# A change to a kernel

A Trainium2 kernel in raw Bass. Each change is traced through the code before it is run; then its result is given, and at the end why.

## The inputs

From the reference program:

~~~python
kernel_name = 'mk_conv_seq_d2_conv_nhwc256_r2_77eefb'
~~~

The reference program's inputs, by name, type and shape:

~~~text
x: float32 [2, 128, 128, 128]
L0_conv_n1_g: float32 [128]
L0_conv_n1_b: float32 [128]
L0_conv_n2_g: float32 [128]
L0_conv_n2_b: float32 [128]
L0_conv_w1: float32 [2, 8, 16, 16]
L0_conv_b1: float32 [2, 8, 16]
L0_conv_w2: float32 [2, 8, 16, 16]
L0_conv_b2: float32 [2, 8, 16]
L0_conv_mw1: float32 [128, 512]
L0_conv_mb1: float32 [512]
L0_conv_mw2: float32 [512, 128]
L0_conv_mb2: float32 [128]
L1_conv_n1_g: float32 [128]
L1_conv_n1_b: float32 [128]
L1_conv_n2_g: float32 [128]
L1_conv_n2_b: float32 [128]
L1_conv_w1: float32 [2, 8, 16, 16]
L1_conv_b1: float32 [2, 8, 16]
L1_conv_w2: float32 [2, 8, 16, 16]
L1_conv_b2: float32 [2, 8, 16]
L1_conv_mw1: float32 [128, 512]
L1_conv_mb1: float32 [512]
L1_conv_mw2: float32 [512, 128]
L1_conv_mb2: float32 [128]
~~~

## The kernel

This version passes the check below. Parts that the changes do not touch are left out, as marked.

~~~python
from contextlib import ExitStack
import numpy as np
import concourse.bass as bass
from concourse import mybir
F32 = mybir.dt.float32
F32R = mybir.dt.float32r
I32 = mybir.dt.int32
ALU = mybir.AluOpType
ACT = mybir.ActivationFunctionType
P = 128
IMAGES, LAYERS = 2, 2
H = W = C = 128
HALF = C // 2
BLOCK = 16
BLOCKS = HALF // BLOCK
LATENT = 4 * C
CHUNKS = LATENT // P
KWS = W // 2
ROWS = 4
TILES = H // ROWS
TOK = ROWS * W
GROUP = 4
CGROUPS = C // GROUP
BATCHES = KWS // GROUP
UNITS = 2 * BATCHES + 2
LN_EPS = 1e-5
LAM = 0.01
DC = float(np.sqrt(H * W))
MAGIC = float(0x5F3759DF - 2 ** 22 - 2 ** 30)
STEPS = [(layer, image) for layer in range(LAYERS) for image in range(IMAGES)]
LAG = 2
PRO_ACT = (7, 6, 6, 3)
CONSTS = 7 * P + 2 * BLOCKS
PAIRS = TILES // 2
EVEN = KWS + 1
PB = 8
R_DVE = 8
R_POOL0 = TILES - R_DVE
Z_DVE0 = TILES - sum(PRO_ACT)
SPEC_IN = 16 * 4
RAW_IN = MLP_IN = 16 * 2
Y_CREDIT = 2
def row_of():
    h = np.arange(P)
    h[:HALF], h[HALF] = np.arange(1, HALF + 1), 0
    return h
# ... lines 47 to 70 left out
    def __init__(self, eng, sem):
        self.eng, self.sem, self.base, self.trip, self.n = eng, sem, 0, None, 0
    def add(self, ins):
        ins.then_inc(self.sem, 1)
        self.n += 1
    def settle(self):
        at = self.base + self.n
        self.eng.wait_ge(self.sem, at if self.trip is None else self.trip * self.per + at)
    def enter(self, trip, per, first):
        self.base, self.n, self.trip, self.per = self.base + self.n - first * per, 0, trip, per
    def leave(self, end):
        assert self.n == self.per, self.n
        self.base, self.n, self.trip = self.base + end * self.per, 0, None
def afno(nc, x, consts, params, out):
    ctx = ExitStack()
    with ctx:
        top = [(nc.sbuf_base + 63) // 64 * 64]
        def at(name, shape, offset, dtype=F32):
            return nc.alloc_sbuf_tensor_at(name, shape, dtype, offset=offset)
        def size(shape):
            return int(np.prod(shape[1:])) * 4
        def sb(name, shape, dtype=F32):
            offset = top[0]
            top[0] = (offset + size(shape) + 31) // 32 * 32
            return at(name, shape, offset, dtype)
        def sem(name):
            return ctx.enter_context(nc.semaphore(name))
        resid = sb("resid", [P, H, C])
        zbuf_at = top[0]
        zbuf = sb("zbuf", [P, H, C])
# ... lines 101 to 104 left out
        FW, FH, IH, DE, DO, IDENT, REVERSE = (cst[:, i * P:(i + 1) * P] for i in range(7))
# ... lines 106 to 115 left out
        gain2, beta2, mb1 = columns[:, 0:1], columns[:, 1:2], columns[:, 2:]
        mb1f = sb("mb1f", [P, CHUNKS])
# ... lines 118 to 126 left out
        mw1raw = at("mw1raw", [P, LATENT], xout_at + size([P, ROWS, C]))
# ... lines 128 to 142 left out
        htl = at("htl", [P, 2, TOK], o, F32R); o += size(htl.shape)
        gel = at("gel", [P, 2, CHUNKS, TOK], o); o += size(gel.shape)
        mw1h = at("mw1h", [P, LATENT], o, F32R); o += size(mw1h.shape)
        mw1l = at("mw1l", [P, LATENT], o, F32R); o += size(mw1l.shape)
        mw2 = at("mw2", [P, CHUNKS, C], o); o += size(mw2.shape)
        mb2rep = at("mb2rep", [P, C], o); o += size(mb2rep.shape)
        assert o <= spec_end
# ... lines 150 to 155 left out
        ps = ctx.enter_context(nc.psum_tensor("ps", [P, 8, 512], F32))
        between = nc.dram_tensor("between", [IMAGES, H, W, C], F32).ap()
# ... lines 158 to 161 left out
        st_pro, z_dve, z_act, gz_done, r_done, r_dve = (
            sem(n) for n in ("st_pro", "z_dve", "z_act", "gz_done", "r_done", "r_dve"))
        s1_mm, a_act, a_dve = (sem(n) for n in ("s1_mm", "a_act", "a_dve"))
        s2_mm, m1_mm, m2_mm = sem("s2_mm"), sem("m1_mm"), sem("m2_mm")
        g_out, e_out, u_out, o_out, v_out, y_done = sem("g_out"), sem("e_out"), sem("u_out"), sem("o_out"), sem("v_out"), sem("y_done")
        t_edge, x_mm = sem("t_edge"), sem("x_mm")
        ih_mm, v_act, v_dve = sem("ih_mm"), sem("v_act"), sem("v_dve")
        mlp_w, mlp_b_mm, mlp_b = sem("mlp_w"), sem("mlp_b_mm"), sem("mlp_b")
        iw_mm, h2_done, rs_done = sem("iw_mm"), sem("h2_done"), sem("rs_done")
        hn_done, t_mm, hi_out, lo_out = sem("hn_done"), sem("t_mm"), sem("hi_out"), sem("lo_out")
        f1_mm, gelu_out, f2_mm, y_out, x_out, mb2_done = (
# ... lines 173 to 176 left out
        dve_own = sem("dve_own")
        source = [x[0], x[1], between[0], between[1]]
        target = [between[0], between[1], out[0], out[1]]
        def tile_of(j, r):
            t = 2 * j + r // 2
            return t * -1 + (TILES - 1) if r % 2 else t
        def rows(dram, h0, n):
            return dram[bass.ds(h0, n), :, :].rearrange("h w c -> w h c")
        def transfers(sp, dram, tile, j, r, done, row0, store):
            last = isinstance(j, int) and 4 * j + r == TILES - 1
            h0 = tile_of(j, r) * ROWS + (1 if r % 2 == 0 or last else 0)
            whole = [(rows(dram, h0, ROWS - last), tile[:, 1:] if last else tile, done)]
            if last:
                whole.append((rows(dram, 0, 1), tile[:, 0:1], row0))
            for far, near, signal in whole:
                sp.dma_start(far if store else near, near if store else far).then_inc(signal, 16)
        block = ctx.enter_context(nc.Block())
        def inverse_std(dve, chain, m2, v, y, t):
            chain.add(dve.tensor_scalar(v, m2, -0.5 / C, -0.5 * LN_EPS, ALU.mult, ALU.add))
            chain.settle()
            chain.add(dve.tensor_scalar(y.bitcast(I32), v.bitcast(I32), -0.5, MAGIC, ALU.mult, ALU.add))
            for _ in range(3):
                chain.settle()
                chain.add(dve.tensor_tensor(t, y, y, ALU.mult))
                chain.settle()
                chain.add(dve.tensor_tensor(t, t, v, ALU.mult))
                chain.settle()
                chain.add(dve.scalar_tensor_tensor(y, t, 1.5, y, ALU.add, ALU.mult))
            chain.settle()
        def spectrum_of(n):
            return n if isinstance(n, int) and n < 2 else n - 2
        def place(c):
            return c % HALF, c // HALF
        def evict_a(copy, q, cg, r):
            dst = spec[:, :, :, bass.ds(GROUP * cg, GROUP), q].rearrange("p k r c -> p (k r) c")
            return copy(dst, ps[:, 2 + r].rearrange("p (i k) -> p k i", i=GROUP))
        def evict_v(copy, cg, r):
            return copy(zbuf[:, :, bass.ds(GROUP * cg, GROUP)], ps[:, r].rearrange("p (i h) -> p h i", i=GROUP))
        @block.sync
        def _(sp):
            def load_spectral(layer):
                p = params[layer]
                sp.dma_start(wraw[:, :, :, :, :], p["blocks"]).then_inc(spec_in, 16)
                sp.dma_start(vectors[:, 0:3, :], p["vectors"]).then_inc(spec_in, 16)
                sp.dma_start(b2rep[:, :, :, :], p["b2"].unsqueeze(0).to_broadcast([P, 2, 2, HALF])).then_inc(spec_in, 16)
                sp.dma_start(betarow[0:1, :], p["n1_b"]).then_inc(spec_in, 16)
            def load_gain(layer):
                sp.dma_start(gain1[:, :], params[layer]["n1_g"].to_broadcast([P, C])).then_inc(gain_in, 16)
            def load_raw(layer):
                sp.dma_start(mw1raw[:, :], params[layer]["mw1"]).then_inc(raw_in, 16)
                sp.dma_start(columns[:, :], params[layer]["columns"]).then_inc(raw_in, 16)
            def load_mlp(layer):
                p = params[layer]
                sp.dma_start(mw2[:, :, :], p["mw2"].rearrange("(m k) c -> k m c", m=CHUNKS)).then_inc(mlp_in, 16)
                sp.dma_start(mb2rep[:, :], p["mb2"].to_broadcast([P, C])).then_inc(mlp_in, 16)
            n = PB * ROWS
# ... lines 233 to 235 left out
            sp.dma_start(resid[:, n:2 * n, :], rows(source[0], n + 1, n)).then_inc(x_in[1], 16)
            sp.dma_start(resid[:, HALF, :], source[0][0]).then_inc(row0_in, 16)
            sp.dma_start(resid[:, HALF + 1:3 * n, :], rows(source[0], HALF + 1, n - 1)).then_inc(x_in[2], 16)
            sp.dma_start(resid[:, 3 * n:, :], rows(source[0], 3 * n, n)).then_inc(x_in[3], 16)
            for s, (layer, _) in enumerate(STEPS):
# ... lines 241 to 246 left out
                load_raw(layer)
                sp.wait_ge(ih_mm, CGROUPS * (s + 1))
                load_mlp(layer)
                if not last and STEPS[s + 1][0] != layer:
                    load_gain(layer + 1)
                    load_spectral(layer + 1)
                def load(j, r):
                    sp.wait_ge(r_done, R_POOL0 + TILES * s + 4 * j + r - 3)
                    transfers(sp, source[s + 1], xnext[:, r], j, r, xn_in[r], row0_in, False)
                def store(j, r):
                    sp.wait_ge(x_out, TILES * s + 4 * j + r + 1)
                    transfers(sp, target[s], xout[:, r % 2], j, r, x_st[r % 2], row0_st, True)
                if not last:
                    for r in range(4):
# ... lines 261 to 278 left out
        def _(pe):
            def dc_bias(n):
                pe.wait_ge(spec_built, n + 1)
                if n:
                    pe.wait_ge(y_out, Y_CREDIT + TILES * IMAGES * n)
                for q in range(2):
                    mm = pe.matmul(ps[:, 7, q:q + 1], w1s[0:HALF, 0, q].rearrange("p r c -> p (r c)"),
                                   beta64[0:HALF, q:q + 1], start=(q == 0), stop=True, skip_group_check=True)
                mm.then_inc(dc_mm, 1)
            def dft_w(s):
                pe.wait_ge(z_dve, Z_DVE0 + TILES * s)
                pe.wait_ge(z_act, sum(PRO_ACT))
                for cg in range(CGROUPS):
                    if cg >= 4:
                        pe.wait_ge(a_dve if cg % 2 else a_act, CGROUPS // 2 * s + (cg - 4) // 2 + 1)
                    for i in range(GROUP):
                        mm = pe.matmul(ps[:, 2 + cg % 4, P * i:P * i + P], zbuf[:, :, GROUP * cg + i], FW,
                                       start=True, stop=True)
                    mm.then_inc(s1_mm, 1)
            def dft_h(s, n):
                g, q = spectrum_of(n), n % 2
                b = g // 2
                if g >= 2:
                    pe.wait_ge(g_out, 2 * BATCHES * s + g - 1)
                for i in range(GROUP):
                    mm = pe.matmul(ps[:, q, P * i:P * i + P],
                                   spec[:, GROUP * b + i, :, :, q].rearrange("p r c -> p (r c)"), FH,
                                   start=True, stop=True)
                mm.then_inc(s2_mm, 1)
            def mix1(s, n):
                g, q = spectrum_of(n), n % 2
                alone = n in (2, 3)
                if not alone:
                    pe.wait_ge(g_out, 2 * BATCHES * s + g + 1)
                if n >= 2:
                    pe.wait_ge(u_out, UNITS * s + n - 1)
                def both(dst, src, w_even, w_odd, start):
                    pe.matmul(dst[:, 0:EVEN], w_even, src[:, 0:EVEN], start=start, stop=True, skip_group_check=True)
                    return pe.matmul(dst[:, EVEN:], w_odd, src[:, EVEN:], start=False, stop=True,
                                     skip_group_check=True)
                even, odd = (w1s[:, i, q].rearrange("p r c -> p (r c)") for i in range(2))
                if alone:
                    dst = ps[:, 2 + q, 0:P].rearrange("p (k j) -> p k j", j=1)
                    mm = both(dst, nyq[HALF:P, q].rearrange("p (k j) -> p k j", j=1), odd[HALF:P], even[HALF:P], True)
                else:
                    dst = ps[:, 2 + q].rearrange("p (k j) -> p k j", j=GROUP)
                    src = gsb[:, q]
                    if g >= 2:
                        mm = both(dst, src, even, odd, True)
                    else:
                        both(dst[:, :, 1:], src[:, :, 1:], even, odd, True)
                        both(dst[:, :, 0:1], src[0:HALF, :, 0:1], even[0:HALF], odd[0:HALF], False)
                        mm = pe.matmul(ps[:, 2 + q, 0:1], IDENT, dcbias[:, q:q + 1], start=False, stop=True,
                                       skip_group_check=True)
                mm.then_inc(m1_mm, 1)
            def mix2(s, n):
                q, kws = n % 2, 1 if n in (2, 3) else GROUP
                pe.wait_ge(o_out, UNITS * s + n + 1)
                if n >= 2:
                    pe.wait_ge(v_out, UNITS * s + n - 1)
                src = osb[:, q].rearrange("p k j -> p (k j)")
                for i in range(kws):
                    mm = pe.matmul(ps[:, 4 + q, P * i:P * i + P], src[:, i:i + (P - 1) * kws + 1:kws],
                                   w2s[:, q].rearrange("p r c -> p (r c)"), start=True, stop=True)
                mm.then_inc(m2_mm, 1)
            def filter_(s):
                pe.wait_ge(a_act, CGROUPS // 2 * (s + 1))
                pe.wait_ge(a_dve, CGROUPS // 2 * (s + 1))
                pe.wait_ge(y_out, Y_CREDIT + TILES * s)
                pe.wait_ge(spec_done, 1 + s // IMAGES)
                dft_h(s, 0)
                dft_h(s, 1)
                mix1(s, 0)
                for n in range(UNITS):
                    if 4 <= n + 2 < UNITS:
                        dft_h(s, n + 2)
                    if n + 1 < UNITS:
                        mix1(s, n + 1)
                    mix2(s, n)
                    if n == 5:
                        edges(s)
            def edges(s):
                pe.wait_ge(t_edge, s + 1)
                for i, m in enumerate((REVERSE, IDENT)):
                    mm = pe.matmul(ps[:, 6, 0:2 * C], m, tedge[:, i].rearrange("p k c -> p (k c)"),
                                   start=(i == 0), stop=(i == 1))
                mm.then_inc(x_mm, 1)
            def idft_h(s):
                pe.wait_ge(y_done, (UNITS + 1) * (s + 1))
                for cg in range(CGROUPS):
                    if cg >= 4:
                        pe.wait_ge(v_dve if cg % 2 else v_act, CGROUPS // 2 * s + (cg - 4) // 2 + 1)
                    for i in range(GROUP):
                        ch, q = place(GROUP * cg + i)
                        mm = pe.matmul(ps[:, cg % 4, P * i:P * i + P],
                                       spec[:, :, :, ch, q].rearrange("p k r -> p (k r)"), IH, start=True, stop=True)
                    mm.then_inc(ih_mm, 1)
            def mlp_bias(s):
                pe.wait_ge(raw_in, RAW_IN * (s + 1))
                for m in range(CHUNKS):
                    mm = pe.matmul(ps[:, 7, m:m + 1], mw1raw[:, P * m:P * m + P], beta2[:, 0:1],
                                   start=(m == 0), stop=(m == CHUNKS - 1), skip_group_check=True)
                mm.then_inc(mlp_b_mm, 1)
            def idft_w(s, p):
                pe.wait_ge(h2_done, TILES * s + 2 * p)
                even = zbuf[:, bass.ds(p * ROWS, ROWS), :]
                odd = zbuf[:, bass.ds(p * -ROWS + (H - ROWS), ROWS), :]
                pe.matmul(ps[:, 6], DE, even, start=True, stop=True)
                if isinstance(p, int) and p == PAIRS - 1:
                    pe.matmul(ps[:, 7, C:], DO, odd[:, 1:], start=True, stop=True, skip_group_check=True)
                    mm = pe.matmul(ps[:, 7, 0:C], DE, odd[:, 0], start=False, stop=True, skip_group_check=True)
                else:
                    mm = pe.matmul(ps[:, 7], DO, odd, start=True, stop=True)
                mm.then_inc(iw_mm, 1)
            def turn(s, n, r):
                pe.wait_ge(hn_done, TILES * s + n + 1)
                if not (isinstance(n, int) and n < 2):
                    pe.wait_ge(lo_out, TILES * s + n - 1)
                for i in range(ROWS):
                    mm = pe.transpose(ps[:, 4 + r % 2, P * i:P * i + P], hn[:, r % 2, i, :], IDENT)
                mm.then_inc(t_mm, 1)
            def fc1(s, n, r, m):
                if m == 0:
                    pe.wait_ge(lo_out, TILES * s + n + 1)
                if not (isinstance(n, int) and n == 0 and m < 2):
                    pe.wait_ge(gelu_out, CHUNKS * TILES * s + CHUNKS * n + m - 1)
                h, l = mw1h[:, P * m:P * m + P], mw1l[:, P * m:P * m + P]
                bank = ps[:, 2 + m % 2]
                pe.matmul(bank, h, hth[:, r % 2, :], start=True, stop=False)
                pe.matmul(bank, h, htl[:, r % 2, :], start=False, stop=False)
                pe.matmul(bank, l, hth[:, r % 2, :], start=False, stop=True).then_inc(f1_mm, 1)
            def fc2(s, n, r, m):
                pe.wait_ge(gelu_out, CHUNKS * TILES * s + CHUNKS * n + m + 1)
                if m == 0:
                    pe.wait_ge(y_out, Y_CREDIT + TILES * s + n - 1)
                for i in range(ROWS):
                    mm = pe.matmul(ps[:, r % 2, P * i:P * i + P], gel[:, r % 2, m, P * i:P * i + P], mw2[:, m, :],
                                   start=(m == 0 and i == 0), stop=(m == CHUNKS - 1), skip_group_check=True)
                if m == CHUNKS - 1:
                    mm.then_inc(f2_mm, 1)
            def mlp(s):
                pe.wait_ge(v_act, CGROUPS // 2 * (s + 1))
                pe.wait_ge(v_dve, CGROUPS // 2 * (s + 1))
                pe.wait_ge(mlp_b, s + 1)
                idft_w(s, 0)
                idft_w(s, 1)
                turn(s, 0, 0)
                pe.wait_ge(mlp_w, s + 1)
                for m in range(CHUNKS):
                    fc1(s, 0, 0, m)
                    if m == 1:
                        turn(s, 1, 1)
                pe.wait_ge(mlp_in, MLP_IN * (s + 1))
                def tile(j, r):
                    n = 4 * j + r
                    known = n if isinstance(j, int) else 4
                    for m in range(CHUNKS):
                        if known + 1 < TILES:
                            fc1(s, n + 1, r + 1, m)
                        fc2(s, n, r, m)
                        if m == 0 and r % 2 == 0 and known + 4 < TILES:
                            idft_w(s, 2 * j + r // 2 + 2)
                        if m == 1 and known + 2 < TILES:
                            turn(s, n + 2, r + 2)
                with pe.Fori(0, TILES // 4 - 2) as j:
                    for r in range(4):
                        tile(j, r)
                for n in range(TILES - 8, TILES):
                    tile(n // 4, n % 4)
            pe.wait_ge(cst_in, 16)
            for s in range(len(STEPS)):
                if s % IMAGES == 0:
                    dc_bias(s // IMAGES)
                dft_w(s)
                filter_(s)
                mlp_bias(s)
                idft_h(s)
                mlp(s)
        @block.scalar
        def _(act):
            def a_out(s, q, j, r):
                act.wait_ge(s1_mm, CGROUPS * s + CGROUPS // 2 * q + 4 * j + r + 1)
                evict_a(act.copy, q, 4 * j + r, r).then_inc(a_act, 1)
            def g_copy(s, n, q, first=False):
                act.wait_ge(s2_mm, 2 * BATCHES * s + spectrum_of(n) + 1)
                if first:
                    act.copy(nyq[HALF:P, q], ps[HALF:P, q, 0:P])
                else:
                    act.wait_ge(m1_mm, UNITS * s + n - 1)
                src = ps[:, q].rearrange("p (j k) -> p k j", j=GROUP)
                act.copy(gsb[:, q], src).then_inc(g_out, 1)
            def e_copy(s, n, q, kws=GROUP):
                act.wait_ge(m1_mm, UNITS * s + n + 1)
                dst = usb[:, q].rearrange("p k j -> p (k j)")[:, 0:EVEN * kws]
                act.copy(dst, ps[:, 2 + q, 0:EVEN * kws]).then_inc(e_out, 1)
            def o_relu(s, n, q, kws=GROUP, first=False):
                act.wait_ge(u_out, UNITS * s + n + 1)
                if not first:
                    act.wait_ge(m2_mm, UNITS * s + n - 1)
                dst = osb[:, q].rearrange("p k j -> p (k j)")[:, 0:P * kws]
                src = usb[:, q].rearrange("p k j -> p (k j)")[:, 0:P * kws]
                act.activation(dst, src, ACT.Relu, bias=b1v[:, q:q + 1]).then_inc(o_out, 1)
            def v_out_(s, cg, r):
                act.wait_ge(ih_mm, CGROUPS * s + cg + 1)
                evict_v(act.copy, cg, r).then_inc(v_act, 1)
            def normal(s, j, r, part):
                n = 4 * j + r
                if part == 0:
                    act.wait_ge(rs_done, PAIRS * s + 2 * j + r // 2 + 1)
                    if not (isinstance(j, int) and n < 2):
                        act.wait_ge(t_mm, TILES * s + n - 1)
                for i in (2 * part, 2 * part + 1):
                    row = resid[:, bass.ds(ROWS * tile_of(j, r) + i, 1), :].rearrange("p h c -> p (h c)")
                    ins = act.activation(hn[:, r % 2, i, :], row, ACT.Identity,
                                         bias=shift[:, r // 2, r % 2 * ROWS + i:r % 2 * ROWS + i + 1],
                                         scale=rstd[:, r // 2, r % 2 * ROWS + i:r % 2 * ROWS + i + 1])
                if part:
                    ins.then_inc(hn_done, 1)
            def hi(s, n, r):
                act.wait_ge(t_mm, TILES * s + n + 1)
                act.copy(hth[:, r % 2, :], ps[:, 4 + r % 2]).then_inc(hi_out, 1)
            def y_copy(s, n, r):
                act.wait_ge(f2_mm, TILES * s + n + 1)
                if not (isinstance(n, int) and s == 0 and n < 2):
                    act.wait_ge(x_st[r % 2], 16 * (TILES // 2 * s) + (n - r % 2) * 8)
                if isinstance(n, int) and n == 1:
                    act.wait_ge(mlp_w, s + 1)
                    if s:
                        act.wait_ge(row0_st, 16 * s)
                act.copy(xout[:, r % 2].rearrange("p h c -> p (h c)"), ps[:, r % 2]).then_inc(y_out, 1)
            def gelu(s, n, r, m):
                act.wait_ge(f1_mm, CHUNKS * TILES * s + CHUNKS * n + m + 1)
                if m == 0 and not (isinstance(n, int) and n < 2):
                    act.wait_ge(f2_mm, TILES * s + n - 1)
                act.activation(gel[:, r % 2, m, :], ps[:, 2 + m % 2], ACT.Gelu, bias=mb1f[:, m:m + 1]).then_inc(
                    gelu_out, 1)
            act.dma_start(cst[:, CONSTS - 2 * BLOCKS:], consts[:, CONSTS - 2 * BLOCKS:]).then_inc(mask_in, 16)
            act.dma_start(cst[:, :CONSTS - 2 * BLOCKS], consts[:, :CONSTS - 2 * BLOCKS]).then_inc(cst_in, 16)
            for b in range(TILES // PB):
                act.wait_ge(st_pro, b + 1)
                for t in range(PB - PRO_ACT[b], PB):
                    for i in range(ROWS):
                        h = (PB * b + t) * ROWS + i
                        ins = act.activation(zbuf[:, h, :], resid[:, h, :], ACT.Identity,
                                             bias=pnm[:, h:h + 1], scale=prs[:, h:h + 1])
                    ins.then_inc(z_act, 1)
            for s in range(len(STEPS)):
                if s:
                    act.wait_ge(r_done, R_POOL0 + TILES * s)
                for q in range(2):
                    with act.Fori(0, CGROUPS // 8) as j:
                        for r in (0, 2):
                            a_out(s, q, j, r)
                act.wait_ge(r_done, R_POOL0 + TILES * s)
                act.wait_ge(r_dve, R_DVE)
                g_copy(s, 0, 0, first=True)
                g_copy(s, 1, 1, first=True)
                for q in range(2):
                    e_copy(s, q, q)
                    o_relu(s, q, q, first=True)
                for q in range(2):
                    e_copy(s, 2 + q, q, kws=1)
                    o_relu(s, 2 + q, q, kws=1)
                    if q == 0:
                        g_copy(s, 4, 0)
                def batch(b, last=False):
                    n = 2 * b + 2
                    g_copy(s, n + 1, 1)
                    e_copy(s, n, 0)
                    o_relu(s, n, 0)
                    if not last:
                        g_copy(s, n + 2, 0)
                    e_copy(s, n + 1, 1)
                    o_relu(s, n + 1, 1)
                with act.Fori(1, BATCHES - 1) as b:
                    batch(b)
                batch(BATCHES - 1, last=True)
                with act.Fori(0, CGROUPS // 4) as j:
                    for r in (0, 2):
                        v_out_(s, 4 * j + r, r)
                act.wait_ge(mlp_b, s + 1)
                for n in range(2):
                    for part in range(2):
                        normal(s, 0, n, part)
                    if n == 0:
                        hi(s, 0, 0)
                for m in range(CHUNKS):
                    if m == 2:
                        hi(s, 1, 1)
                    gelu(s, 0, 0, m)
                def tile(j, r):
                    n = 4 * j + r
                    known = n if isinstance(j, int) else 4
                    for m in range(CHUNKS):
                        if m == 1 and known:
                            y_copy(s, n - 1, (r - 1) % 4)
                        if m == 2 and known + 2 < TILES:
                            hi(s, n + 2, (r + 2) % 4)
                        if known + 1 < TILES:
                            gelu(s, n + 1, (r + 1) % 4, m)
                        if m == 0 and known + 2 < TILES:
                            normal(s, j + (r + 2) // 4, (r + 2) % 4, 1)
                        if m == 3 and known + 3 < TILES:
                            normal(s, j + (r + 3) // 4, (r + 3) % 4, 0)
                normal(s, 0, 2, 0)
                for r in range(4):
                    tile(0, r)
                with act.Fori(1, TILES // 4 - 1) as j:
# ... lines 587 to 592 left out
        def _(dve):
            own = Chain(dve, dve_own)
            def build_spectral(n):
                dve.wait_ge(spec_in, SPEC_IN * (n + 1))
                if n:
                    dve.wait_ge(ih_mm, CGROUPS * n * IMAGES)
                re, im = slice(0, HALF), slice(HALF, P)
                jobs = [(w1s[:, 0], wraw[:, 0], [(re, 0, 0, 0), (re, 1, 1, 0), (im, 0, 1, 1), (im, 1, 0, 0)]),
                        (w1s[:, 1], wraw[:, 0], [(re, 0, 1, 0), (re, 1, 0, 1), (im, 0, 0, 0), (im, 1, 1, 0)]),
                        (w2s[:, :], wraw[:, 1], [(re, 0, 0, 0), (re, 1, 1, 0), (im, 0, 1, 1), (im, 1, 0, 0)])]
                for dst, raw, parts in jobs:
                    for part, col, j, sign in parts:
                        for q in range(2):
                            src = raw[part, j, q, :].unsqueeze(1).to_broadcast([HALF, BLOCKS, BLOCK])
                            m = mask[part, sign, :].unsqueeze(2).to_broadcast([HALF, BLOCKS, BLOCK])
                            to = dst[part, q, col, :].rearrange("p (b o) -> p b o", b=BLOCKS)
                            own.add(dve.tensor_tensor(to, src, m, ALU.mult))
                own.settle()
# ... lines 611 to 620 left out
            def bn(buf, row, to):
                for i in range(ROWS - 2, -1, -2):
                    src = buf[:, bass.ds(row + i, 2), :].rearrange("p h c -> p c h")
                    ins = dve.bn_stats(to[:, i:i + 2, :].rearrange("p h k -> p (h k)"), src)
                return ins
# ... lines 626 to 628 left out
            for b in range(TILES // PB):
                dve.wait_ge(x_in[b], 16)
                if b == TILES // PB // 2:
                    dve.wait_ge(row0_in, 16)
                h0 = PB * ROWS * b
                own_rows = slice(h0, h0 + PB * ROWS)
                for t in range(PB):
                    h = h0 + ROWS * t
                    own.add(bn(resid, h, pst[:, h:h + ROWS, :]))
                own.settle()
# ... lines 639 to 643 left out
                for t in range(PB - PRO_ACT[b]):
                    for i in range(ROWS):
                        h = h0 + ROWS * t + i
                        ins = dve.tensor_scalar(zbuf[:, h, :], resid[:, h, :], pst[:, h, 1:2], prs[:, h:h + 1],
                                                ALU.subtract, ALU.mult)
                    ins.then_inc(z_dve, 1)
            def a_out(s, q, j, r):
                dve.wait_ge(s1_mm, CGROUPS * s + CGROUPS // 2 * q + 4 * j + r + 1)
                evict_a(dve.tensor_copy, q, 4 * j + r, r).then_inc(a_dve, 1)
            def residual(t):
                if t == R_POOL0:
                    dve.wait_ge(gain_in, 16)
                    dve.wait_ge(z_dve, Z_DVE0)
                    dve.wait_ge(z_act, sum(PRO_ACT))
                else:
                    dve.wait_ge(r_dve, t - R_POOL0)
                h = slice(ROWS * t, ROWS * t + ROWS)
                g = gain1[:, :].unsqueeze(1).to_broadcast([P, ROWS, C])
                own.add(dve.tensor_tensor(gz0[:, :, :], zbuf[:, h, :], g, ALU.mult))
                own.settle()
                dve.tensor_tensor(resid[:, h, :], resid[:, h, :], gz0[:, :, :], ALU.add).then_inc(r_dve, 1)
            def combine(s, n, q, kws=GROUP):
                dve.wait_ge(e_out, UNITS * s + n + 1)
                odd = ps[:, 2 + q, EVEN * kws:P * kws].rearrange("p (k j) -> p k j", j=kws)
                u = usb[:, q].rearrange("p k j -> p (k j)")[:, 0:P * kws].rearrange("p (k j) -> p k j", j=kws)
                ops = (ALU.add, ALU.subtract) if kws > 1 else (ALU.subtract, ALU.add)
                dve.tensor_tensor(u[:, EVEN:], u[:, 1:KWS], odd, ops[1])
                ins = dve.tensor_tensor(u[:, 1:KWS], u[:, 1:KWS], odd, ops[0])
                ins.then_inc(u_out, 1)
            def shrink(s, n, b, q, kws=GROUP):
                dve.wait_ge(m2_mm, UNITS * s + n + 1)
                bias = b2rep[:, q].rearrange("p r c -> p (r c)").unsqueeze(1).to_broadcast([P, kws, P])
                v = vsb[:, q].rearrange("p j r c -> p j (r c)")[:, 0:kws]
                cl = csb[:, q].rearrange("p j r c -> p j (r c)")[:, 0:kws]
                src = ps[:, 4 + q, 0:P * kws].rearrange("p (j k) -> p j k", j=kws)
                dve.tensor_tensor(v, src, bias, ALU.add).then_inc(v_out, 1)
                dve.wait_ge(v_out, UNITS * s + n + 1)
                own.add(dve.tensor_scalar(cl, v, -LAM, LAM, ALU.max, ALU.min))
                own.settle()
                v, cl = vsb[:, q], csb[:, q]
                if kws == 1 or isinstance(b, int) and b == 0:
                    edge = yedge[:, 0 if kws > 1 else 1, :, :, q]
                    ins = dve.tensor_tensor(edge, v[:, 0], cl[:, 0], ALU.subtract)
                    if kws == 1:
                        ins.then_inc(y_done, 1)
                        return
                    own.add(ins)
                    dst, v, cl = spec[:, 1:GROUP, :, :, q], v[:, 1:], cl[:, 1:]
                else:
                    dst = spec[:, bass.ds(GROUP * b, GROUP), :, :, q]
                dve.tensor_tensor(dst, v, cl, ALU.subtract).then_inc(y_done, 1)
            def edges(s):
                dve.wait_ge(y_done, (UNITS + 1) * s + 4)
                own.settle()
                shift = yedge[0:1, 0, 0].rearrange("p c q -> p q c")
                own.add(dve.tensor_tensor(shift, shift, betarow[0:1, :].rearrange("p (q c) -> p q c", q=2), ALU.add))
                own.settle()
                for i, op in enumerate((ALU.add, ALU.subtract)):
                    ins = dve.tensor_tensor(tedge[:, i], yedge[:, :, 0].rearrange("p k c q -> p k (c q)"),
                                            yedge[:, :, 1].rearrange("p k c q -> p k (c q)"), op)
                ins.then_inc(t_edge, 1)
            def edges_out(s):
                dve.wait_ge(x_mm, s + 1)
                dve.tensor_scalar(spec[:, 0].rearrange("p r c q -> p (r c q)"), ps[:, 6, 0:2 * C], 0.5, None,
                                  ALU.mult).then_inc(y_done, 1)
            def v_out_(s, cg, r):
                dve.wait_ge(ih_mm, CGROUPS * s + cg + 1)
                evict_v(dve.tensor_copy, cg, r).then_inc(v_dve, 1)
            def split_weights(s):
                dve.wait_ge(raw_in, RAW_IN * (s + 1))
                own.add(dve.tensor_scalar(mw1h[:, :], mw1raw[:, :], gain2[:, 0:1], None, ALU.mult))
                own.settle()
                dve.scalar_tensor_tensor(mw1l[:, :], mw1raw[:, :], gain2[:, 0:1], mw1h[:, :].bitcast(F32),
                                         ALU.mult, ALU.subtract).then_inc(mlp_w, 1)
            def shift_bias(s):
                dve.wait_ge(mlp_b_mm, s + 1)
                dve.tensor_tensor(mb1f[:, :], ps[:, 7, 0:CHUNKS], mb1[:, :], ALU.add).then_inc(mlp_b, 1)
            def rows_of(buf, j, r, n=ROWS, i=0):
                return buf[:, bass.ds(ROWS * tile_of(j, r) + i, n), :].rearrange("p h c -> p (h c)")
            def h2(s, i, h):
                dve.wait_ge(iw_mm, PAIRS * s + 2 * i + h + 1)
                last = isinstance(i, int) and 2 * i + h == PAIRS - 1
                top, low = (resid[:, bass.ds(ROWS * tile_of(i, 2 * h + e), ROWS), :] for e in range(2))
                even = ps[:, 6].rearrange("p (h c) -> p h c", h=ROWS)
                odd = ps[:, 7].rearrange("p (h c) -> p h c", h=ROWS)
                own.add(dve.tensor_tensor(top, even, top, ALU.add))
                if last:
                    dve.tensor_tensor(low[:, 0:1], odd[:, 0:1], low[:, 0:1], ALU.add)
                    own.add(dve.tensor_tensor(low[:, 1:], even[:, 2::-1], low[:, 1:], ALU.add))
                    own.settle()
                    dve.tensor_tensor(top[:, 0:3], odd[:, :0:-1], top[:, 0:3], ALU.add)
                    ins = dve.tensor_tensor(low[:, 1:], low[:, 1:], odd[:, 1:], ALU.subtract)
                else:
                    own.add(dve.tensor_tensor(low, even[:, ::-1], low, ALU.add))
                    own.settle()
                    dve.tensor_tensor(top, odd[:, ::-1], top, ALU.add)
                    ins = dve.tensor_tensor(low, low, odd, ALU.subtract)
                ins.then_inc(h2_done, 2)
            def lower(s, n, r):
                dve.wait_ge(hi_out, TILES * s + n + 1)
                dve.tensor_tensor(htl[:, r % 2, :], ps[:, 4 + r % 2], hth[:, r % 2, :].bitcast(F32),
                                  ALU.subtract).then_inc(lo_out, 1)
            def z_new(i, h, e):
                for k in range(ROWS):
                    row = 2 * ROWS + e * ROWS + k
                    ins = dve.tensor_scalar(rows_of(zbuf, i, 2 * h + e, 1, k), xnext[:, 2 * h + e, k, :],
                                            stats[:, h, row, 1:2], rstd[:, h, row:row + 1],
                                            ALU.subtract, ALU.mult)
                ins.then_inc(z_dve, 1)
            for s in range(len(STEPS)):
# ... lines 754 to 756 left out
                for q in range(2):
                    if s == 0:
                        for j in range(CGROUPS // 8):
                            for r in (1, 3):
                                a_out(s, q, j, r)
                            residual(R_POOL0 + q * CGROUPS // 8 + j)
                    else:
                        with dve.Fori(0, CGROUPS // 8) as j:
                            for r in (1, 3):
                                a_out(s, q, j, r)
                combine(s, 0, 0)
                combine(s, 1, 1)
                shrink(s, 0, 0, 0)
                combine(s, 2, 0, kws=1)
                shrink(s, 1, 0, 1)
                combine(s, 3, 1, kws=1)
                shrink(s, 2, BATCHES, 0, kws=1)
                combine(s, 4, 0)
                shrink(s, 3, BATCHES, 1, kws=1)
                edges(s)
                def batch(b, last=False):
                    for q in range(2):
                        if not (last and q):
                            combine(s, 2 * b + 3 + q, 1 - q)
                        shrink(s, 2 * b + 2 + q, b, q)
                batch(1)
                edges_out(s)
                with dve.Fori(2, BATCHES - 1) as b:
                    own.enter(b, 2, 2)
                    batch(b)
                own.leave(BATCHES - 1)
                batch(BATCHES - 1, last=True)
                shift_bias(s)
                with dve.Fori(0, CGROUPS // 4) as j:
                    for r in (1, 3):
                        v_out_(s, 4 * j + r, r)
                def pair(i, h):
                    q = 2 * i + h
                    known = q if isinstance(i, int) else 4
                    main = known < PAIRS
                    nxt = not last and known >= LAG
                    if main:
                        if known >= 2:
                            dve.wait_ge(hn_done, TILES * s + 2 * q - 2)
                        h2(s, i, h)
                    if 1 <= known <= PAIRS:
                        lower(s, 2 * q - 2, (2 * h - 2) % 4)
                    if main:
                        dve.wait_ge(h2_done, TILES * s + 2 * q + 2)
                        for e in range(2):
                            ins = bn(resid, tile_of(i, 2 * h + e) * ROWS, stats[:, h, e * ROWS:(e + 1) * ROWS, :])
                    if nxt:
                        for e in range(2):
                            dve.wait_ge(xn_in[2 * h + e], 16 * (TILES // 4 * s + i))
                            if isinstance(i, int) and 2 * (q - LAG) + e == TILES - 1:
                                dve.wait_ge(row0_in, 16 * (s + 2))
                            rows_ = slice((2 + e) * ROWS, (3 + e) * ROWS)
                            ins = bn(xnext[:, 2 * h + e], 0, stats[:, h, rows_, :])
                    if main or nxt:
                        own.add(ins)
                        own.settle()
                        a, b = 0 if main else 2 * ROWS, 4 * ROWS if nxt else 2 * ROWS
                        inverse_std(dve, own, stats[:, h, a:b, 2], var[:, a:b], rstd[:, h, a:b], nt0[:, a:b])
                    if main:
                        dve.scalar_tensor_tensor(shift[:, h], stats[:, h, 0:2 * ROWS, 1], -1.0, rstd[:, h, 0:2 * ROWS],
                                                 ALU.mult, ALU.mult).then_inc(rs_done, 1)
                    if nxt:
                        z_new(i - 1, h, 0)
                        z_new(i - 1, h, 1)
                    if 1 <= known <= PAIRS:
                        lower(s, 2 * q - 1, (2 * h - 1) % 4)
                pair(0, 0)
                split_weights(s)
                pair(0, 1)
                with dve.Fori(1, PAIRS // 2 - 1) as i:
                    own.enter(i, 2 * 14, 1)
                    for h in range(2):
                        pair(i, h)
                own.leave(PAIRS // 2 - 1)
                for q in range(PAIRS - 2, PAIRS + LAG):
                    pair(q // 2, q % 2)
                if s + 1 < len(STEPS) and STEPS[s + 1][0] != STEPS[s][0]:
                    build_spectral(STEPS[s + 1][0])
        @block.gpsimd
        def _(pool):
            def scale(h0, tmp):
                z = zbuf[:, h0, :]
                g = gain1[:, :].unsqueeze(1).to_broadcast([P, ROWS, C])
                pool.tensor_tensor(tmp, z, g, ALU.mult).then_inc(gz_done, 1)
            def residual(h0, xtile, tmp):
                pool.tensor_tensor(resid[:, h0, :], xtile, tmp, ALU.add).then_inc(r_done, 1)
            pool.wait_ge(gain_in, 16)
            done = [0, 0]
            for t in range(R_POOL0):
                who = 0 if t % PB < PB - PRO_ACT[t // PB] else 1
                done[who] += 1
                pool.wait_ge((z_dve, z_act)[who], done[who])
                if t >= 2:
                    pool.wait_ge(r_done, t - 1)
                h = slice(ROWS * t, ROWS * t + ROWS)
                scale(h, xout[:, t % 2])
                pool.wait_ge(gz_done, t + 1)
                residual(h, resid[:, h, :], xout[:, t % 2])
            for s in range(len(STEPS)):
# ... lines 861 to 864 left out
                def x_new(s, j, r):
                    n = 4 * j + r
                    pool.wait_ge(y_out, Y_CREDIT + TILES * s + n + 1)
                    pool.wait_ge(mb2_done, TILES * s + n + 1)
                    first = 2 * ROWS * j + r // 2 * ROWS
                    if r % 2:
                        first = first * -1 + (H - ROWS)
                    t = resid[:, bass.ds(first, ROWS), :].rearrange("p h c -> p (h c)")
                    y = xout[:, r % 2].rearrange("p h c -> p (h c)")
                    pool.tensor_tensor(y, y, t, ALU.add).then_inc(x_out, 1)
                def bias(s, j, r):
                    t = resid[:, bass.ds(ROWS * tile_of(j, r), ROWS), :]
                    b = mb2rep[:, :].unsqueeze(1).to_broadcast([P, ROWS, C])
                    pool.tensor_tensor(t, t, b, ALU.add).then_inc(mb2_done, 1)
                def tile(j, r):
                    n = 4 * j + r
                    known = n if isinstance(j, int) else 8
                    nxt = not last
                    main = known < TILES
                    m = n - 4
                    again = nxt and known >= 4
                    if again:
                        h0 = bass.ds(ROWS * tile_of(j - 1, r), ROWS)
                        pool.wait_ge(z_dve, Z_DVE0 + TILES * s + m + 1)
                        pool.wait_ge(r_done, R_POOL0 + TILES * s + m - 1)
                        scale(h0, gz[:, r % 2])
                    if 4 <= known < TILES + 4:
                        x_new(s, j - 1, r)
                    if again:
                        pool.wait_ge(gz_done, R_POOL0 + TILES * s + m + 1)
                        pool.wait_ge(x_out, TILES * s + m + 1)
                    if 2 <= known <= TILES + 1:
                        pool.wait_ge(hn_done, TILES * s + n - 1)
                        bias(s, j + (r - 2) // 4, (r - 2) % 4)
                    if again:
                        residual(h0, xnext[:, r], gz[:, r % 2])
                for n in range(8):
                    tile(n // 4, n % 4)
# ... lines 903 to 908 left out
_PARAMS = ["n1_g", "n1_b", "n2_g", "n2_b", "w1", "b1", "w2", "b2", "mw1", "mb1", "mw2", "mb2"]
def kernel(**inputs):
# ... lines 911 to 916 left out
    def given(name, a):
        a = _np.ascontiguousarray(a)
        arrays[f"in_{name}_dram"] = a
        return nc.dram_tensor(f"in_{name}_dram", a.shape, _mybir.dt.from_np(a.dtype), kind="ExternalInput").ap()
    def laid_out(layer):
        p = {n: _np.asarray(inputs[f"L{layer}_conv_{n}"]) for n in _PARAMS}
        def twice(a):
            return _np.concatenate([a, a], 0)
        def by_row(w):
            return w.reshape(2, 2, HALF, BLOCK).transpose(2, 0, 1, 3)
        b1 = p["b1"].reshape(2, 2, HALF).transpose(0, 2, 1).reshape(P, 2)
        return {
            "blocks": twice(_np.stack([by_row(p["w1"]), by_row(p["w2"])], 1)),
            "vectors": _np.stack([twice(p["n1_g"].reshape(2, HALF).T), twice(p["n1_b"].reshape(2, HALF).T), b1], 1),
            "b2": p["b2"].reshape(2, 2, HALF).transpose(1, 0, 2),
            "n1_b": p["n1_b"][None],
            "n1_g": p["n1_g"][None],
            "mw1": p["mw1"],
            "mw2": p["mw2"],
            "mb2": p["mb2"][None],
            "columns": _np.concatenate([p["n2_g"][:, None], p["n2_b"][:, None], p["mb1"].reshape(CHUNKS, P).T], 1),
        }
    x = given("x", inputs["x"])
    consts = given("consts", dft_constants())
    params = [{n: given(f"L{layer}_{n}", a) for n, a in laid_out(layer).items()} for layer in range(LAYERS)]
    out = nc.dram_tensor("out_0_dram", (IMAGES, H, W, C), _mybir.dt.float32, kind="ExternalOutput").ap()
# ... lines 943 to 946 left out
~~~

## The check

Each version is built for the chip and then run in the instruction-level simulator with its race detector on. The run must end, and the outputs must be finite and agree with the reference within bounds. A version can fail by a data race, a semaphore race, a deadlock, NaN or inf, wrong values, a read of memory that it has not written, or a refusal by the build. The simulator fills memory that was never written with NaN and refuses most reads of bytes that still belong to an earlier tile.

## Change 1, to the kernel above

~~~diff
--- before.py
+++ after.py
@@ -342,12 +342,14 @@
                                    w2s[:, q].rearrange("p r c -> p (r c)"), start=True, stop=True)
                 mm.then_inc(m2_mm, 1)
             def filter_(s):
-                pe.wait_ge(a_act, CGROUPS // 2 * (s + 1))
-                pe.wait_ge(a_dve, CGROUPS // 2 * (s + 1))
+                for a in (a_act, a_dve):
+                    pe.wait_ge(a, CGROUPS // 2 * s + CGROUPS // 4)
                 pe.wait_ge(y_out, Y_CREDIT + TILES * s)
+                dft_h(s, 0)
+                for a in (a_act, a_dve):
+                    pe.wait_ge(a, CGROUPS // 2 * (s + 1))
+                dft_h(s, 1)
                 pe.wait_ge(spec_done, 1 + s // IMAGES)
-                dft_h(s, 0)
-                dft_h(s, 1)
                 mix1(s, 0)
                 for n in range(UNITS):
                     if 4 <= n + 2 < UNITS:
@@ -364,8 +366,10 @@
                                    start=(i == 0), stop=(i == 1))
                 mm.then_inc(x_mm, 1)
             def idft_h(s):
-                pe.wait_ge(y_done, (UNITS + 1) * (s + 1))
+                pe.wait_ge(y_done, (UNITS + 1) * (s + 1) - 1)
                 for cg in range(CGROUPS):
+                    if cg == CGROUPS // 2:
+                        pe.wait_ge(y_done, (UNITS + 1) * (s + 1))
                     if cg >= 4:
                         pe.wait_ge(v_dve if cg % 2 else v_act, CGROUPS // 2 * s + (cg - 4) // 2 + 1)
                     for i in range(GROUP):
@@ -376,7 +380,7 @@
             def mlp_bias(s):
                 pe.wait_ge(raw_in, RAW_IN * (s + 1))
                 for m in range(CHUNKS):
-                    mm = pe.matmul(ps[:, 7, m:m + 1], mw1raw[:, P * m:P * m + P], beta2[:, 0:1],
+                    mm = pe.matmul(ps[:, 5, m:m + 1], mw1raw[:, P * m:P * m + P], beta2[:, 0:1],
                                    start=(m == 0), stop=(m == CHUNKS - 1), skip_group_check=True)
                 mm.then_inc(mlp_b_mm, 1)
             def idft_w(s, p):
@@ -417,16 +421,24 @@
                 if m == CHUNKS - 1:
                     mm.then_inc(f2_mm, 1)
             def mlp(s):
-                pe.wait_ge(v_act, CGROUPS // 2 * (s + 1))
-                pe.wait_ge(v_dve, CGROUPS // 2 * (s + 1))
-                pe.wait_ge(mlp_b, s + 1)
-                idft_w(s, 0)
+                pe.wait_ge(h2_done, TILES * s)
+                for half in range(2):
+                    for v in (v_act, v_dve):
+                        pe.wait_ge(v, CGROUPS // 2 * s + CGROUPS // 4 * (half + 1))
+                    c = slice(HALF * half, HALF * half + HALF)
+                    for bank, m, h0 in ((6, DE, 0), (7, DO, H - ROWS)):
+                        dst = ps[:, bank].rearrange("p (h c) -> p h c", h=ROWS)[:, :, c]
+                        mm = pe.matmul(dst, m, zbuf[:, h0:h0 + ROWS, c], start=(half == 0), stop=True,
+                                       skip_group_check=True)
+                mm.then_inc(iw_mm, 1)
+                mlp_bias(s)
                 idft_w(s, 1)
                 turn(s, 0, 0)
                 pe.wait_ge(mlp_w, s + 1)
                 for m in range(CHUNKS):
                     fc1(s, 0, 0, m)
                     if m == 1:
+                        pe.wait_ge(mlp_b, s + 1)
                         turn(s, 1, 1)
                 pe.wait_ge(mlp_in, MLP_IN * (s + 1))
                 def tile(j, r):
@@ -451,7 +463,6 @@
                     dc_bias(s // IMAGES)
                 dft_w(s)
                 filter_(s)
-                mlp_bias(s)
                 idft_h(s)
                 mlp(s)
         @block.scalar
@@ -553,15 +564,16 @@
                 with act.Fori(1, BATCHES - 1) as b:
                     batch(b)
                 batch(BATCHES - 1, last=True)
+                act.wait_ge(y_done, (UNITS + 1) * (s + 1))
                 with act.Fori(0, CGROUPS // 4) as j:
                     for r in (0, 2):
                         v_out_(s, 4 * j + r, r)
-                act.wait_ge(mlp_b, s + 1)
                 for n in range(2):
                     for part in range(2):
                         normal(s, 0, n, part)
                     if n == 0:
                         hi(s, 0, 0)
+                act.wait_ge(mlp_b, s + 1)
                 for m in range(CHUNKS):
                     if m == 2:
                         hi(s, 1, 1)
@@ -717,7 +729,7 @@
                                          ALU.mult, ALU.subtract).then_inc(mlp_w, 1)
             def shift_bias(s):
                 dve.wait_ge(mlp_b_mm, s + 1)
-                dve.tensor_tensor(mb1f[:, :], ps[:, 7, 0:CHUNKS], mb1[:, :], ALU.add).then_inc(mlp_b, 1)
+                dve.tensor_tensor(mb1f[:, :], ps[:, 5, 0:CHUNKS], mb1[:, :], ALU.add).then_inc(mlp_b, 1)
             def rows_of(buf, j, r, n=ROWS, i=0):
                 return buf[:, bass.ds(ROWS * tile_of(j, r) + i, n), :].rearrange("p h c -> p (h c)")
             def h2(s, i, h):
@@ -786,7 +798,6 @@
                     batch(b)
                 own.leave(BATCHES - 1)
                 batch(BATCHES - 1, last=True)
-                shift_bias(s)
                 with dve.Fori(0, CGROUPS // 4) as j:
                     for r in (1, 3):
                         v_out_(s, 4 * j + r, r)
@@ -827,6 +838,7 @@
                         lower(s, 2 * q - 1, (2 * h - 1) % 4)
                 pair(0, 0)
                 split_weights(s)
+                shift_bias(s)
                 pair(0, 1)
                 with dve.Fori(1, PAIRS // 2 - 1) as i:
                     own.enter(i, 2 * 14, 1)
~~~

### Trace

1. Constants: CGROUPS=32, BATCHES=16, UNITS=34, TILES=32, CHUNKS=4. Hunks:
- `filter_`: `dft_h(s,0)` runs after `a_act`, `a_dve` ≥ 16s+8, `dft_h(s,1)` after 16s+16; `spec_done` moves below both (banks 0, 1, `spec`).
- `idft_h`: first wait `y_done` ≥ 35s+34, full 35s+35 at cg=16 (banks 0–3, `spec`).
- `mlp_bias`: bank 7 becomes bank 5.
- `mlp`: `idft_w(s,0)` is written inline in two channel halves (banks 6, 7, `zbuf`, `v_act`, `v_dve`, `iw_mm`); `mlp_bias` follows it; the `mlp_b` wait moves before `turn(s,1,1)`.
- Main PE loop: the `mlp_bias` call leaves.
- ACT: new `y_done` wait before evictions; `mlp_b` wait moves before the gelus.
- `shift_bias`: reads bank 5, and moves after `split_weights`.

2. Is the q=0 half of `spec` complete at count 16s+8? ACT runs q=0 with j=0..3, r=0,2: cg 0,2,…,14, eight increments. DVE does cg 1,…,15, also eight. Together they fill `spec[..., 0:64, 0]`. `dft_h(s,0)` reads `spec[:, i, :, :, 0]`, i=0..3. Concurrent evictions write index q=1, different elements. Each semaphore has one incrementing engine, so count 8 names a fixed instruction. `dft_h(s,1)` waits for 16. Bank 0 was last read by `y_copy`, and `pe.wait_ge(y_out, ...)` still stands ahead of both calls.

3. Does anything need `spec_done` earlier? `dft_h` reads `spec` and `FH` only. In `filter_`, `w1s` and `dcbias` are first read in `mix1(s,0)`, directly below the moved wait. The tail of `build_spectral` is left out. `g_copy(s,0,0)` now implies only `a_dve` ≥ 16s+8; it writes `gsb`, `nyq`, whose offsets are left out. It still waits `r_done`, `r_dve` and `s2_mm`, and the Trainium skill, page "TensorE: Matmul & The Clock Gate", states that matmuls start and end in program order, so every `dft_w` read of `zbuf` precedes that increment.

4. What does `y_done` = 35s+34 mean? DVE gives 34 `shrink` increments plus one `edges_out`: 35. The last batch runs `combine(33)`, `shrink(32)` (q=0), `shrink(33)` (q=1). Count 34 is `shrink(32)`; only the q=1 write of batch 15 is outstanding. cg 0..15 covers c=0..63, `place` gives q=0. cg=16 is c=64, q=1, behind the full wait. The `spec` reads are covered.

5. Are banks 0–3 free at count 34? Banks 0, 1: `mix1(32)` and `mix1(33)` waited `g_out` 32s+31 and 32s+32, all `g_copy` reads, earlier on PE. Banks 2, 3: `mix2(33)` waited `o_out` 34s+34, which follows `u_out` 34s+34 (`combine(33)`), which follows `e_out` 34s+34. `mix2(33)` precedes `idft_h` on PE, so the chain closes by semaphores. `shrink(33)` reads bank 5, which `idft_h` never writes.

6. Can an eviction into `zbuf` hit filter scratch that `shrink(33)` still reads? The offsets of `vsb`, `csb` are left out. ACT is held by the new `act.wait_ge(y_done, 35(s+1))`. On DVE the neighbours are the last `shrink` subtract (reads `vsb[:,1]`, `csb[:,1]`, writes `spec`) and `v_out_(s,1,1)` (reads bank 1, writes `zbuf`). That is at most a write after a read in one in-order queue; the stale case measured in the Trainium skill, page "VectorE: DVE Perf Modes", is a read after a write, and the copy reads nothing that `shrink` wrote. Deadlock? PE at cg=4 waits `v_act` 16s+1; ACT waits `y_done` 35s+35; that needs `m2_mm` 34s+34, issued before `idft_h`. No cycle forms.

7. Halved first inverse transform. `v_act` = 16s+8 is j=0..3, cg 0,2,…,14; `v_dve` likewise the odd ones: channels 0..63, which is `c` for half 0. Half 1 waits 16s+16. Rows: 0:4 with DE into bank 6, 124:128 with DO into bank 7, equal to `idft_w` at p=0. Operands are `[128,4,64]`, 256 columns within one bank; PSUM destination, SBUF sources. Flags: half 0 has `start=True`, which by the Trainium skill, page "PSUM — Partial Sum Buffer", clears the bits of the whole bank, and a strided output sets bits only on its own columns. Half 1 with `start=False` finds clear bits and overwrites. No other start lands in banks 6 or 7 between. All 512 columns are written before `iw_mm` 16s+1, attached to the fourth matmul.

8. Earlier readers of banks 6, 7: `h2` of the prior step, closed by `pe.wait_ge(h2_done, TILES * s)`; `edges_out`, counted in `y_done`; the `dc_bias` result, consumed in left-out lines ahead of `spec_done`. The removed `mlp_b` wait guarded the `shift_bias` read of bank 7, which no longer exists.

9. Bank 5. Prior reader: `shrink(33)`, complete at `y_done` 35s+35, waited at cg=16. `mlp_bias` writes columns 0..3, first with start, the rest onto cleared bits. `shift_bias` waits `mlp_b_mm` and reads exactly `0:CHUNKS`. The next writer is `turn(s,1,1)` into `4 + 1 % 2` = 5, preceded by `pe.wait_ge(mlp_b, s + 1)`. `turn(s,0,0)` uses bank 4 and `fc1` banks 2, 3 meanwhile, so no engine shares bank 5 during the read.

10. SBUF operands of the bias path. `mw1raw` occupies slot 1 of `xout`; the later PE read must end before `y_copy(s,1)` writes there. ACT waits `mlp_b` before its first gelu, and `mlp_b` follows `mlp_b_mm`; `y_copy` comes later on ACT. `mb1` needs `raw_in`: `split_weights` waits for it just above. `mb1f` is read by gelu after the moved wait. Its previous readers, the gelus of step s−1, were all awaited by `fc2` on PE before this `mlp_b_mm`. `normal` lost the `mlp_b` wait but keeps `rs_done`, which follows `iw_mm` and so all of `idft_h`; the buffers placed below `spec_end` are safe. `load_mlp` waits `ih_mm` 32(s+1), which lies behind the full `y_done`.

11. Cycle test at s=0. PE: `iw_mm`=1, `mlp_bias` (needs `raw_in` 32; the SP lines ahead of `load_raw` are left out and unchanged, and formerly had to pass even earlier), `mlp_b_mm`=1. DVE: `pair(0,0)` gives `h2_done`=2, `rs_done`=1; `mlp_w`=1; `mlp_b`=1. PE: `idft_w(0,1)` needs `h2_done` 2, gives `iw_mm`=2; `turn(0,0,0)` needs `hn_done` 1 from ACT `normal`. ACT: `hi`, `normal(1)` (`rs_done` 1), `mlp_b`, gelu. DVE `pair(0,1)`: `h2`, then `lower(0)` gives `lo_out`=1 for `fc1`. At s=3 the thresholds are 96, 56, 64, 139, 140, and per-step totals are unchanged. Every wait has its increment upstream.

12. Weighing. No certain fault was found. The riskiest new accesses are the early q=0 reads of `spec` beside q=1 writes, element-disjoint and closed by the `a_act`/`a_dve` counts and by `if cg == CGROUPS // 2: pe.wait_ge(y_done, ...)`, and the early evictions into `zbuf`, closed on ACT by the new `y_done` wait and resting on queue order on DVE. A data race report there remains possible; the version is expected to pass.

Verdict before the run: it passes the check (chance of passing: 80 in 100).

### Result

The version failed with a data race.

~~~text
RaceCondition: Single-core race (core 0)
WRITE(zbuf_50) without proper synchronization with prior op READ(vsb_73) which is DVE instruction #390, but this WRITE is only synchronized with DVE instructions through #389.
Prior Instruction I-9985 : DVE TensorTensor wait:S[dve_own]>=155 out=[dt.float32@spec_51_set+15361:[[16384, 128], [2, 512]]] in=[dt.float32@vsb_73_set+512:[[1024, 128], [1, 512]], dt.float32@csb_74_set+512:[[1024, 128], [1, 512]]] op=AluOpType.subtract  update:S[y_done]++1
Current Instruction I-9996 : DVE TensorCopy out=[dt.float32@zbuf_50_set:R[DVE_tmp_10003][[16384, 128], [128, 128], [1, 4]]] in=[dt.float32@ps_set+512:[[4096, 128], [1, 128], [128, 4]]]  update:S[v_dve]++1
~~~

## Trying a fix

Step 6 found this very pair and dismissed it as queue order: DVE #390, the `shrink(33)` subtract, reads `vsb[:,1]` and `csb[:,1]`; I-9996, `v_out_(s,1,1)` from bank 1, writes `zbuf`, synchronized only through #389. DVE needs the full `y_done` wait that ACT received.

~~~diff
--- before.py
+++ after.py
@@ -799,4 +799,5 @@
                 own.leave(BATCHES - 1)
                 batch(BATCHES - 1, last=True)
+                dve.wait_ge(y_done, (UNITS + 1) * (s + 1))
                 with dve.Fori(0, CGROUPS // 4) as j:
                     for r in (1, 3):
~~~

The added wait needs all 35(s + 1) increments of `y_done`, the last from the subtract of `shrink(33)` that stands before it on DVE, so every scratch read ends before the first DVE eviction. All those increments come from earlier DVE instructions, so no cycle or count error arises. The early `idft_h` matmuls and the split transform stay. The remaining risk is a later race that this one hid, in the halved transform or the moved bias; their printed waits appear complete. Chance of passing: 86 in 100.

The patched version passed the check.

The run confirms that ordering the DVE evictions behind the full `y_done` count clears the report, with the early `idft_h` matmuls, split transform and moved bias kept; it tests none of those hunks alone, and it was not run on a chip. The wait cures the fault and gives up only the DVE overlap with that subtract. Restoring the full wait at the head of `idft_h` would also close it, but undo that hunk.

## Why change 1 failed

The deciding rule comes from the race detector: for this pair it asks for a semaphore chain from the read to the write, and DVE queue order does not count. In the passing kernel `ih_mm` supplied the chain, because every `idft_h` matmul lay behind `pe.wait_ge(y_done, (UNITS + 1) * (s + 1))`.

Whether a chip would return wrong data for this pair is not shown: the report is the simulator's, and no version was run on a chip.

The trace in hindsight. Step 6 closed the pair with "at most a write after a read in one in-order queue". It took issue order to protect the read, resting on a page that measures the read-after-write case; the same page says that an instruction that is not held can start before earlier ones finish. Step 4 had found "only the q=1 write of batch 15 is outstanding" but followed that instruction's write to `spec`, not its reads. The diff showed the gap: ACT received `act.wait_ge(y_done, ...)` before its evictions, and the twin DVE loop had no such line until the patched version. The kernel's own practice is mixed: DVE's `residual` waits on `r_dve` before it rewrites `gz0`, while `combine` rewrites `u[:, 1:KWS]` right after reading it with no wait and passes. Step 12 listed the access as "resting on queue order on DVE" and still forecast a pass.

To carry over. When a wait is lowered so that a producer's last instruction is no longer covered, list that instruction's reads as well as its writes, and check every later writer of possibly aliased bytes, on each engine, for a semaphore chain to it. Do not count on queue order to close a same-engine write after a read in raw Bass: the race detector refused it here, where `zbuf` was written over bytes of `vsb`.
